# A change to a kernel

A Trainium2 kernel in raw Bass. Each change is traced through the code before it is run; then its result is given, and at the end why.

## The inputs

The reference program's inputs, by name, type and shape:

~~~text
L0_attn_x: float32 [8, 512, 128]
L0_attn_w_qkv: float32 [384, 128]
L0_attn_b_qkv: float32 [384]
L0_attn_w_out: float32 [128, 128]
L0_attn_b_out: float32 [128]
L0_ffn_w_gate: float32 [352, 128]
L0_ffn_w_up: float32 [352, 128]
L0_ffn_w_down: float32 [128, 352]
L1_attn_slope_rate: float32 [8, 1, 1]
L1_attn_qkvu_w: float32 [512, 128]
L1_attn_qkvu_b: float32 [512]
L1_attn_out_w: float32 [128, 128]
L1_attn_out_b: float32 [128]
L1_attn_theta: float32 [8, 1, 16]
L1_ffn_w_gate: float32 [352, 128]
L1_ffn_w_up: float32 [352, 128]
L1_ffn_w_down: float32 [128, 352]
L2_attn_Wq: float32 [128, 128]
L2_attn_Wk: float32 [128, 128]
L2_attn_Wv: float32 [128, 128]
L2_attn_Wo: float32 [128, 128]
L2_attn_pek: float32 [257, 8]
L2_attn_pev: float32 [257, 8]
L2_ffn_wqkv: float32 [2, 128, 1536]
L2_ffn_q_scale: float32 [2, 64]
L2_ffn_k_scale: float32 [2, 64]
L2_ffn_wo: float32 [2, 512, 128]
L2_ffn_ln_g: float32 [2, 128]
L2_ffn_ln_b: float32 [2, 128]
L2_ffn_w1: float32 [2, 128, 682]
L2_ffn_b1: float32 [2, 682]
L2_ffn_w2: float32 [2, 341, 128]
L2_ffn_b2: float32 [2, 128]
L3_attn_wq: float32 [128, 128]
L3_attn_bq: float32 [128]
L3_attn_wu: float32 [128, 128]
L3_attn_bu: float32 [128]
L3_ffn_router_w: float32 [8, 128]
L3_ffn_w1: float32 [8, 128, 512]
L3_ffn_w2: float32 [8, 512, 128]
~~~

## The kernel

This version passes the check below. Parts that the changes do not touch are left out, as marked.

~~~python
from contextlib import ExitStack
import numpy as np
import concourse.bass as bass
from concourse import mybir
F32 = mybir.dt.float32
BF16 = mybir.dt.bfloat16
I32 = mybir.dt.int32
U32 = mybir.dt.uint32
ALU = mybir.AluOpType
ACT = mybir.ActivationFunctionType
AX = mybir.AxisListType
P = 128
B, S, D = 8, 512, 128
NT = B * S // P
TB = S // P
# ... lines 16 to 20 left out
LQ = 64
# ... lines 22 to 36 left out
    def sb(self, name, shape, dt=F32):
        return self.stack.enter_context(self.nc.sbuf_tensor(f"{self.stage}_{name}", shape, dt))
    def ps(self, name, shape, dt=F32):
# ... lines 40 to 97 left out
        loaded = s.sem("loaded")
# ... lines 99 to 107 left out
        mean, var, t1, rstd = (s.sb(n, [P, NT]) for n in ("mean", "var", "t1", "rstd"))
        ring = s.sb("ring", [P, 2, TB, P])
        pt = s.ps("pt", [P, 2, TB * P])
        var_ready, sd_ready = s.sem("var_ready"), s.sem("sd_ready")
# ... lines 112 to 195 left out
        loaded = [s.sem("loaded0"), s.sem("loaded1")]
        turned, copied = s.sem("turned"), s.sem("copied")
# ... lines 198 to 219 left out
def softmax_heads(nc, stage, ident, qd3, kd3, out_d, mode, masks=None, extra=None, vall=None, skew=None):
# ... lines 221 to 224 left out
    with Scope(nc, stage) as s:
# ... lines 226 to 231 left out
        PTS = s.sb("PTS", [P, 2, 4, NPT, S])
# ... lines 233 to 242 left out
        scores_ready, max_ready, probs_ready = s.sem("scores_ready"), s.sem("max_ready"), s.sem("probs_ready")
        pt_ready, pt_by_dve, pt_by_act = s.sem("pt_ready"), s.sem("pt_by_dve"), s.sem("pt_by_act")
        v_read, v_ready, vr_ready = s.sem("v_read"), s.sem("v_ready"), s.sem("vr_ready")
        pv_done, o_copied = s.sem("pv_done"), s.sem("o_copied")
# ... lines 247 to 249 left out
            RS = s.sb("RS", [P, 4, TB, P])
            PB = s.sb("PB", [P, 2, TB, P])
# ... lines 252 to 608 left out
        normed, y_ready, added = s.sem("normed"), s.sem("y_ready"), s.sem("added")
# ... lines 610 to 672 left out
        v_ready, v_copied = s.sem("v_ready"), s.sem("v_copied")
# ... lines 674 to 743 left out
def turned_attention(nc, stage, X, qd3, kd3, od, rd, w, bias, ident_bf, full, scale=1.0, vall=None, fixed=None,
                     mask=None, sel=None):
    KA = KR6 + (4 if fixed is not None else 0)
    KX = KA + MROWS
    with Scope(nc, stage) as s:
        QS, KS = s.sb("QS", [P, 2, 8 * S], BF16), s.sb("KS", [P, 2, 8 * S], BF16)
        PTS = s.sb("PTS", [P, 2, 4, TB, S])
# ... lines 751 to 759 left out
        loaded = [s.sem("loaded0"), s.sem("loaded1")]
        k_loaded, k_grouped = [s.sem("k_loaded0"), s.sem("k_loaded1")], s.sem("k_grouped")
        fixed_loaded, init_done = s.sem("fixed_loaded"), s.sem("init_done")
        scores_ready, max_ready, hilo = s.sem("scores_ready"), s.sem("max_ready"), s.sem("hilo")
        mt_ready, mt_copied = s.sem("mt_ready"), s.sem("mt_copied")
        mt_loaded = [s.sem("mt_loaded0"), s.sem("mt_loaded1")]
        st_ready, probs_ready, pv_done, o_copied = s.sem("st_ready"), s.sem("probs_ready"), s.sem("pv_done"), s.sem("o_copied")
# ... lines 767 to 772 left out
        normed, y_ready, added = s.sem("normed"), s.sem("y_ready"), s.sem("added")
# ... lines 774 to 787 left out
        END = 32 * (B - 1) + 54
# ... lines 789 to 798 left out
        def freed(kind, k):
            return {"s": max_ready, "m": mt_copied, "v": vr_ready, "y": added}[kind], k + 1
# ... lines 801 to 950 left out
            def scores(a):
                T, i = a // 8, a % 8
                p, j = i // 4, i % 4
                b, g = T // 4, q_cols(T % 4, p)
                if a % 32 == 0:
                    pe.wait_ge(loaded[b % 2], 16 * 2 * (b // 2 + 1))
                    if full:
                        pe.wait_ge(k_grouped, b + 1)
                    else:
                        pe.wait_ge(k_loaded[b % 2], 16 * 2 * (b // 2 + 1))
                w = width(j)
                both = slot("s", a)
                for par in range(2):
                    out = both[:, par, :]
                    x, y = (KS, QS) if full else (QS, KS)
                    last = pe.matmul(out[:, 0:w], cols(x, KA, b % 2, par, g, j * P, P), cols(y, KA, b % 2, par, g, 0, w),
                                     start=True, stop=full, skip_group_check=True)
                    if mask is not None:
                        rows = slice(64 * par, 64 * par + 64)
                        for v in range(2):
                            last = pe.matmul(out[:, w - P:w], mask[1][rows, v, :], mask[0][rows, v, :], start=False, stop=(v == 1),
                                             skip_group_check=True)
                last.then_inc(scores_ready, 1)
            def attend(n):
                T, kb = n // 4, n % 4
                pe.wait_ge(probs_ready, 2 * (8 * T + 2 * kb + 2))
                if kb == 0:
                    pe.wait_ge(vr_ready, T + 1)
                    if T >= 1:
                        pe.wait_ge(o_copied, T)
                q0 = 0 if full else kb * P
                for h in range(4):
                    last = pe.matmul(o_ps[32 * h:32 * h + 32, q0:S], VR[:, T % 2, h, kb, :], PTS[:, T % 2, h, kb, q0:S],
                                     start=(kb == 0), stop=(kb == TB - 1), skip_group_check=True)
                last.then_inc(pv_done, 1)
# ... lines 986 to 1089 left out
def bcast(ap, n):
    return bass.AP(ap.tensor, ap.offset, [list(d) for d in ap.ap] + [[0, n]])
# ... lines 1092 to 1099 left out
    dve.tensor_reduce(sc, blocks(x), AX.X, ALU.max, apply_absolute_value=True)
# ... lines 1101 to 1125 left out
        loaded, rounded, turned, copied = s.sem("loaded"), s.sem("rounded"), s.sem("turned"), s.sem("copied")
# ... lines 1127 to 1166 left out
        ht_ready, hqt_ready, y_ready, y_added = (s.sem(n) for n in ("ht_ready", "hqt_ready", "y_ready", "y_added"))
# ... lines 1168 to 1236 left out
def newton_rstd(dve, rstd, var, t):
    dve.tensor_tensor(t, rstd, rstd, ALU.mult)
    dve.drain()
    dve.tensor_tensor(t, t, var, ALU.mult)
    dve.drain()
    dve.tensor_scalar(t, t, -0.5, 1.5, ALU.mult, ALU.add)
    dve.drain()
    return dve.tensor_tensor(rstd, rstd, t, ALU.mult)
def linear_attention(nc, stage, X, XNT, ident, c, slope, theta, bias, out_bias, WT, WO):
    with Scope(nc, stage) as s:
# ... lines 1247 to 1259 left out
        KT = s.sb("KT", [P, 2, TB, P])
# ... lines 1261 to 1263 left out
        OB, UO, UT, SQ = s.sb("OB", [P, TB * P]), s.sb("UO", [P, TB * P]), s.sb("UT", [P, TB * P]), s.sb("SQ", [P, P])
# ... lines 1265 to 1397 left out
        def _(pe):
            pe.wait_ge(tables_b, 1)
            pe.sem_inc(vu_ready, 1)
            def batch(i, u):
# ... lines 1402 to 1407 left out
                for j in range(TB):
                    dst = vu_ps[:, j // 2, (j % 2) * 256:(j % 2) * 256 + 256]
# ... lines 1410 to 1434 left out
                for g in range(2):
                    pe.wait_ge(ed_ready, HL * b + 4 * g + 4)
                    for j in range(TB):
                        c0 = j * P + g * 64
# ... lines 1439 to 1456 left out
def relative_tables(nc, stage, ident, pek, pev, skew_base, skew_d, rel_k, rel_v):
    with Scope(nc, stage) as s:
# ... lines 1459 to 1464 left out
        loaded, less_far, turned, split, stored, stacked = (
            s.sem(n) for n in ("loaded", "less_far", "turned", "split", "stored", "stacked"))
# ... lines 1467 to 1501 left out
NE, EF = 8, 512
# ... lines 1503 to 1507 left out
def route(nc, stage, XNT, routerT, c, COEF):
    with Scope(nc, stage) as s:
# ... lines 1510 to 1552 left out
        def _(dve):
            def step(ins):
# ... lines 1555 to 1567 left out
            for k, v in enumerate((v1, v2)):
# ... lines 1569 to 1572 left out
                dve.tensor_tensor(OHs[k][:], iota, bcast(idx[:], NE), ALU.is_equal).then_inc(onehot_ready, 1)
# ... lines 1574 to 1593 left out
def experts(nc, stage, X, XNT, COEF, W1, W2):
    NF = EF // P
    with Scope(nc, stage) as s:
# ... lines 1597 to 1601 left out
        def _(pe):
            def up(b, e):
                for f in range(NF):
# ... lines 1605 to 1607 left out
                    pe.matmul(h_ps[:, f, :], W1[:, e, f * P:(f + 1) * P], XNT[:, ds(b * S, S)], start=True, stop=True).then_inc(h_ready, 1)
# ... lines 1609 to 1628 left out
        def _(act):
            def batch(b):
                for e in range(NE):
# ... lines 1632 to 1634 left out
                    for f in range(NF):
                        act.wait_ge(h_ready, NF * n + f + 1)
                        act.activation(HT[:, e % 2, f, :], h_ps[:, f, :], ACT.Gelu).then_inc(h_gelu, 1)
# ... lines 1638 to 1641 left out
        def _(dve):
            cf = COEF[:].rearrange("p t e -> p (t e)")
            with dve.Fori(0, B) as b:
                for e in range(NE):
                    dve.wait_ge(y_ready, NE * b + e + 1)
                    for j in range(TB):
                        xs = X[:, ds(4 * b + j, 1), :].rearrange("p a f -> p (a f)")
                        last = dve.scalar_tensor_tensor(xs, y_ps[:, e % 2, j * P:(j + 1) * P], cf[:, ds((4 * b + j) * NE + e, 1)], xs,
                                                        ALU.mult, ALU.add)
                    last.then_inc(y_added, 1)
                    dve.drain()
LOCH = 8
LHID = 341
LINNER = LOCH * 64
# ... lines 1656 to 1668 stand in the diff
        V = s.sb("V", [P, 2, TB, 2, LINNER])
        NRM, RN, NT1 = s.sb("NRM", [P, TB, 2, LOCH]), s.sb("RN", [P, TB, 2, LOCH]), s.sb("NT1", [P, TB, 2, LOCH])
        QT, KT = s.sb("QT", [P, 4, S]), s.sb("KT", [P, 4, LQ + S])
# ... lines 1672 to 1686 stand in the diff
        def heads(a):
            return a.rearrange("p (h d) -> p h d", h=LOCH)
        def over_heads(a, lo, n):
            return bass.AP(a.tensor, a.offset + lo, [list(a.ap[0]), [0, LOCH], [1, n]])
        def at(t, d):
            v = (t - d) // PERIOD
            return v if (t - d) % PERIOD == 0 and 0 <= v < NV else None
# ... lines 1694 to 1723 stand in the diff
                for q in range(4):
                    for blk in range(2):
                        for par in range(2):
                            r = slice(64 * par, 64 * par + 64)
                            last = pe.matmul(both[64 * blk:64 * blk + 64, par, q * P:(q + 1) * P],
# ... lines 1729 to 1744 stand in the diff
                pe.wait_ge(m["pt_dve"], n + 1)
                for q in range(4):
                    for blk in range(2):
                        for par in range(2):
                            h = 2 * q + par
                            last = pe.matmul(out[64 * par:64 * par + 64, q * P + LQ * blk:q * P + LQ * blk + LQ],
# ... lines 1751 to 1827 stand in the diff
                    last.then_inc(m["yt_ready"], 1)
        @block.sync
        def _(sp):
            loads = []
            for n in range(2):
                loads += [(WQKV[:, n, :], w["wqkv"][n]), (WO[:, n], w["wo"][n].rearrange("(c p) f -> p c f", p=P)), (W1[:, n, :], w["w1"][n]),
                          (B2[:, n:n + 1], column(w["b2"][n])), (GB[:, n, 0:1], column(w["ln_g"][n])), (GB[:, n, 1:2], column(w["ln_b"][n]))]
                for k, (c0, r) in enumerate(LCHUNKS):
                    loads += [(W2[0:r, n, k, :], w["w2"][n][c0:c0 + r, :])]
                    for i in range(2):
                        loads += [(B1[0:r, n, i, k:k + 1], column(w["b1"][n][i * LHID + c0:i * LHID + c0 + r]))]
            for dst, src in loads:
                sp.dma_start(dst, src).then_inc(m["loaded"], 16)
            sp.wait_ge(m["loaded"], 16 * len(loads))
# ... lines 1842 to 1848 stand in the diff
                        sp.wait_ge(m["o_ready"], TB * (v - 1))
                    sp.dma_start(V[64:P, v % 2, :, 1, :], V[0:64, v % 2, :, 0, :]).then_inc(v_shifted[v % 2], 16)
                    sp.dma_start(V[0:64, v % 2, 1:TB, 1, :], V[64:P, v % 2, 0:TB - 1, 0, :]).then_inc(v_shifted[v % 2], 16)
        @block.gpsimd
        def _(pool):
            pool.memset(HT[:], 0.0)
            pool.memset(KT[:], 0.0)
# ... lines 1856 to 1861 stand in the diff
            for t in range(END):
                v = at(t, 0)
                if v is not None:
                    if v >= 1:
                        pool.wait_ge(m["q_ready"], 12 * v)
                    if v >= B:
                        pool.wait_ge(m["y_done"], v - B + 1)
                    y = stream(v)
                    pool.tensor_copy(HT[0:64, :], y[0:64, :])
# ... lines 1871 to 1891 stand in the diff
                        pool.wait_ge(m["ce_ready"], v)
# ... lines 1893 to 1926 stand in the diff
                            if v >= 1:
                                dve.wait_ge(m["qkt_ready"], 2 * (TB * (v - 1) + j) + i + 1)
                            dve.tensor_tensor(heads(QK[:, j, i, :]), heads(raw), over_heads(TAB[:, v // B, i, 0, j, :], 0, 64), ALU.mult)
                            if n >= 2:
                                dve.wait_ge(m["added"], n - 1)
                            for half in range(2):
                                o, r = 32 * half, 32 - 32 * half
# ... lines 1934 to 1995 stand in the diff
                        to = YT[:, v * S:(v + 1) * S]
                    else:
# ... lines 1998 to 2004 stand in the diff
                    dve.tensor_tensor(x, ps[:, where["x", v], :], x, ALU.add).then_inc(m["x_done"], 1)
            dve.drain()
        @block.scalar
# ... lines 2008 to 2016 stand in the diff
                        if n >= 2:
                            act.wait_ge(m["pt_ready"], n - 1)
                        for h in range(LOCH):
# ... lines 2020 to 2088 stand in the diff
    return v.rearrange("(p a) -> p a", a=1)
def row(v):
    return v.rearrange("(a p) -> a p", a=1)
def token_tiles(a):
    return a.rearrange("b (j p) f -> p (b j) f", p=P)
# ... lines 2094 to 2098 left out
def causal_attention(nc, X, XNT, ident, cst, scratch, i):
    with Scope(nc, "a0") as s:
        W, bias, rows = s.sb("W", [P, 4, P]), s.sb("bias", [P, 2]), s.sb("rows", [1, 2, P])
# ... lines 2102 to 2154 left out
        qd, kd, od, _ = scratch
# ... lines 2156 to 2190 left out
def reshaped_attention(nc, X, XNT, ident, cst, scratch, i):
    with Scope(nc, "a3") as s:
        W, bias = s.sb("W", [P, 2, P]), s.sb("bias", [P, 1])
# ... lines 2194 to 2207 left out
def expert_layer(nc, X, XNT, ident, cst, i):
    with Scope(nc, "f3") as s:
        W1, W2 = s.sb("W1", [P, NE, EF]), s.sb("W2", [P, NE, EF // P, P])
# ... lines 2211 to 2218 left out
def network(nc, i, cst, out):
    with Scope(nc, "net") as s:
        X, XN, XNT = s.sb("X", [P, NT, P]), s.sb("XN", [P, NT, P]), s.sb("XNT", [P, B * S])
        ident = s.sb("ident", [P, P])
        turned = (nc.dram_tensor("query_rows_d", (B, KR6, H * S), BF16).ap(),
                  nc.dram_tensor("key_rows_d", (B, KR6, H * S), BF16).ap(),
                  nc.dram_tensor("heads_d", (B, H, HD + 1, S), F32).ap(), nc.dram_tensor("inverse_sums_d", (B, H, S), F32).ap())
# ... lines 2226 to 2267 left out
~~~

## The check

Each version is built for the chip and then run in the instruction-level simulator with its race detector on. The run must end, and the outputs must be finite and agree with the reference within bounds. A version can fail by a data race, a semaphore race, a deadlock, NaN or inf, wrong values, a read of memory that it has not written, or a refusal by the build. The simulator fills memory that was never written with NaN and refuses most reads of bytes that still belong to an earlier tile.

## Change 1, to the kernel above

~~~diff
--- before.py
+++ after.py
@@ -1656,13 +1656,34 @@
 LCHUNKS = [(0, P), (P, P), (2 * P, LHID - 2 * P)]
 NV = 2 * B
 PERIOD = 16
+PROJECT, TURN, ATTEND = 1, 16, 18
+OUT = ATTEND + 6 + 4 * (TB - 1) + 1
+NORM = OUT + 3
+FEED = NORM + 7
+END = PERIOD * (NV - 1) + FEED + 7
+RSQRT = float(0x5F3759DF)
+def rsqrt_seed(dve, y, x):
+    dve.tensor_scalar(y.bitcast(I32), x.bitcast(I32), 1, None, ALU.logical_shift_right)
+    dve.drain()
+    return dve.tensor_scalar(y.bitcast(I32), y.bitcast(I32), -1.0, RSQRT, ALU.mult, ALU.add)
+def rsqrt_steps(eng, y, x, t):
+    for _ in range(3):
+        eng.tensor_tensor(t, y, y, ALU.mult)
+        eng.drain()
+        eng.tensor_tensor(t, t, x, ALU.mult)
+        eng.drain()
+        eng.tensor_scalar(t, t, -0.5, 1.5, ALU.mult, ALU.add)
+        eng.drain()
+        last = eng.tensor_tensor(y, y, t, ALU.mult)
+        eng.drain()
+    return last
 def local_network(nc, stage, X, XNT, YT, ident, c, w):
     with Scope(nc, stage) as s:
         WQKV, WO = s.sb("WQKV", [P, 2, 3 * LINNER]), s.sb("WO", [P, 2, 4, P])
         W1, W2 = s.sb("W1", [P, 2, 2 * LHID]), s.sb("W2", [P, 2, 3, P])
         B1, B2, GB = s.sb("B1", [P, 2, 2, 3]), s.sb("B2", [P, 2]), s.sb("GB", [P, 2, 2])
         TAB = c["TAB"]
-        mean_of = s.sb("mean_of", [P, P])
+        centre, ones, mean_of = s.sb("centre", [P, P]), s.sb("ones", [P, P]), s.sb("mean_of", [P, 1])
         HT = s.sb("HT", [P, S])
         SQ, T2 = s.sb("SQ", [P, 2, LINNER]), s.sb("T2", [P, 2, LINNER])
         QK = s.sb("QK", [P, TB, 2, LINNER])
@@ -1672,15 +1693,15 @@
         MX, SM = s.sb("MX", [P, 2, LOCH]), s.sb("SM", [P, 2, LOCH])
         PB, PT = s.sb("PB", [P, 2, LOCH, P]), s.sb("PT", [P, 2, LOCH, P])
         OT, Y2 = s.sb("OT", [P, 4, S]), s.sb("Y2", [P, S])
-        H2, CE, H2N = s.sb("H2", [P, S]), s.sb("CE", [P, S]), s.sb("H2N", [P, S])
-        VE, RS = s.sb("VE", [P, S]), s.sb("RS", [P, S])
-        GE, FH = s.sb("GE", [P, 2, S]), s.sb("FH", [P, 3, S])
+        H2, VE, H2N = s.sb("H2", [P, S]), s.sb("VE", [P, S]), s.sb("H2N", [P, S])
+        VAR, RS, TN, DIAG = s.sb("VAR", [P, TB]), s.sb("RS", [P, TB]), s.sb("TN", [P, TB]), s.sb("DIAG", [P, TB, P])
+        GE, FH = s.sb("GE", [P, 3, S]), s.sb("FH", [P, 3, S])
         ps = s.ps("ps", [P, 8, S])
-        names = ("loaded", "weights_in", "zeros_made", "ht_ready", "q_ready", "sq_ready", "v_copied", "turned", "reduced", "added",
-                 "nrm_ready", "sd_ready", "rn_ready", "qk_scaled", "qkt_ready", "qkt_copied", "s_ready", "max_ready", "probs_ready",
-                 "normed", "pt_ready", "pt_act", "pt_dve", "o_ready", "o_copied", "wo_ready", "y2_ready", "h2_ready", "mean_ready",
-                 "ce_ready", "cs_ready", "var_ready", "ve_ready", "fsd_ready", "hn_ready", "g_ready", "gelu_ready", "fh_ready",
-                 "f_ready", "y_done", "yt_ready", "x_done")
+        names = ("loaded", "weights_in", "zeros_made", "gain_in", "shift_ready", "shift_in", "ht_ready", "q_ready", "sq_ready", "v_copied",
+                 "turned", "reduced", "added", "seed_ready", "rn_ready", "qk_scaled", "qkt_ready", "qkt_copied", "s_ready", "max_ready",
+                 "probs_ready", "normed", "pt_ready", "pt_act", "pt_dve", "o_ready", "o_copied", "wo_ready", "y2_ready", "h2_ready",
+                 "ce_ready", "cs_ready", "var_ready", "vseed_ready", "diag_ready", "rs_ready", "rs_copied", "hn_ready", "gate_ready", "gelu_ready",
+                 "up_ready", "fh_ready", "f_ready", "y_done", "yt_ready", "x_done")
         m = {n: s.sem(n) for n in names}
         v_shifted = [s.sem("v_shifted0"), s.sem("v_shifted1")]
         block = s.block()
@@ -1694,30 +1715,28 @@
         def stream(v):
             cols = slice(v % B * S, (v % B + 1) * S)
             return XNT[:, cols] if v < B else YT[:, cols]
-        END = PERIOD * (NV - 1) + 52
-        where, holder, turn = {}, {}, [0]
+        where = {}
         def freed(kind, v, a=0, i=0):
             n = 2 * (TB * v + a) + i + 1
-            return {"q": ((m["turned"], n),), "v": ((m["v_copied"], TB * v + a + 1),), "t": ((m["qkt_copied"], n),),
-                    "s": ((m["probs_ready"], TB * v + a + 1),), "pa": ((m["pt_act"], TB * v + a + 1),),
-                    "pd": ((m["pt_dve"], TB * v + a + 1),), "o": ((m["o_copied"], TB * v + a + 1),), "w": ((m["y2_ready"], v + 1),),
-                    "mean": ((m["ce_ready"], v + 1),), "var": ((m["ve_ready"], v + 1),), "gate": ((m["gelu_ready"], 3 * v + a + 1),),
-                    "up": ((m["fh_ready"], 3 * v + a + 1),), "f": ((m["y_done"], v + 1),), "x": ((m["x_done"], v - B + 1),)}[kind]
+            return {"q": (m["turned"], n), "v": (m["v_copied"], TB * v + a + 1), "t": (m["qkt_copied"], n),
+                    "s": (m["probs_ready"], TB * v + a + 1), "pa": (m["pt_act"], TB * v + a + 1),
+                    "pd": (m["pt_dve"], TB * v + a + 1), "o": (m["o_copied"], TB * v + a + 1), "w": (m["y2_ready"], v + 1),
+                    "ce": (m["hn_ready"], v + 1), "var": (m["vseed_ready"], v + 1), "rs": (m["rs_copied"], v + 1),
+                    "gate": (m["gelu_ready"], 3 * v + a + 1), "up": (m["fh_ready"], 3 * v + a + 1),
+                    "f": (m["y_done"], v + 1), "x": (m["x_done"], v - B + 1)}[kind]
         @block.tensor
         def _(pe):
-            def take(n, *key):
-                if n == 2 and turn[0] % 2:
-                    turn[0] += 1
-                for k in range(n):
-                    bank = (turn[0] + k) % 8
-                    for sem, count in freed(*holder[bank]) if bank in holder else ():
-                        pe.wait_ge(sem, count)
-                    holder[bank] = key
-                where[key] = turn[0] % 8
-                turn[0] += n
-                return ps[:, where[key], :] if n == 1 else ps[:, where[key]:where[key] + 2, :]
-            def scores(v, j):
-                both = take(2, "s", v, j)
+            holder, until = {}, [0] * 8
+            def take(n, t, *key):
+                bank = min(range(0, 8, n), key=lambda k: max(until[k:k + n]))
+                for k in range(bank, bank + n):
+                    if k in holder:
+                        pe.wait_ge(*freed(*holder[k]))
+                    holder[k], until[k] = key, t
+                where[key] = bank
+                return ps[:, bank, :] if n == 1 else ps[:, bank:bank + 2, :]
+            def scores(v, j, t):
+                both = take(2, t + 1, "s", v, j)
                 pe.wait_ge(m["qkt_copied"], 2 * (TB * v + j) + 2)
                 for par in range(2):
                     pe.matmul(both[:, par, :], c["ident_bf"][:], c["band"][:, 1 if j == 0 else 0, :], start=True, stop=True)
@@ -1729,16 +1748,16 @@
                                              QT[r, q, j * P + LQ * blk:j * P + LQ * blk + LQ], KT[r, q, j * P + LQ * blk:j * P + LQ * blk + P],
                                              start=False, stop=True, skip_group_check=True)
                 last.then_inc(m["s_ready"], 1)
-            def turn_probs(v, j):
+            def turn_probs(v, j, t):
                 n = TB * v + j
-                halves = take(1, "pa", v, j), take(1, "pd", v, j)
+                halves = take(1, t + 1, "pa", v, j), take(1, t + 1, "pd", v, j)
                 pe.wait_ge(m["normed"], n + 1)
                 for h in range(LOCH):
                     last = pe.transpose(halves[h // 4][:, (h % 4) * P:(h % 4 + 1) * P], PB[:, j % 2, h, :], ident[:])
                 last.then_inc(m["pt_ready"], 1)
-            def attend(v, j):
+            def attend(v, j, t):
                 n = TB * v + j
-                out = take(1, "o", v, j)
+                out = take(1, t + 1, "o", v, j)
                 if j == 0:
                     pe.wait_ge(v_shifted[v % 2], 32 * (v // 2 + 1))
                 pe.wait_ge(m["pt_act"], n + 1)
@@ -1751,77 +1770,89 @@
                                              V[:, v % 2, j, 1 - blk, 64 * h:64 * h + 64], PT[:, j % 2, 4 * par + q, LQ * blk:LQ * blk + LQ],
                                              start=True, stop=True)
                 last.then_inc(m["o_ready"], 1)
-            def project(v, j, i):
-                out = take(1, "v", v, j) if i == 2 else take(1, "q", v, j, i)
+            def project(v, j, i, t):
+                out = take(1, t + 1, "v", v, j) if i == 2 else take(1, t + 1, "q", v, j, i)
                 if j == 0 and i == 0:
                     pe.wait_ge(m["ht_ready"], v + 1)
                 pe.matmul(out, HT[:, j * P:(j + 1) * P], WQKV[:, v // B, i * LINNER:(i + 1) * LINNER], start=True, stop=True).then_inc(m["q_ready"], 1)
-            def turn_qk(v, j, i):
-                out = take(1, "t", v, j, i)
+            def turn_qk(v, j, i, t):
+                out = take(1, t + 1, "t", v, j, i)
                 pe.wait_ge(m["qk_scaled"], 2 * (TB * v + j) + i + 1)
                 for q in range(4):
                     last = pe.transpose(out[:, q * P:(q + 1) * P], QK[:, j, i, q * P:(q + 1) * P], ident[:])
                 last.then_inc(m["qkt_ready"], 1)
             pe.wait_ge(m["weights_in"], 1)
             pe.wait_ge(m["zeros_made"], 1)
+            for n in range(2):
+                for i in range(2):
+                    for k, (c0, r) in enumerate(LCHUNKS):
+                        last = pe.matmul(ps[0:r, 0, 6 * n + 3 * i + k:6 * n + 3 * i + k + 1], W1[:, n, i * LHID + c0:i * LHID + c0 + r], GB[:, n, 1:2],
+                                         start=True, stop=True)
+            last.then_inc(m["shift_ready"], 1)
+            pe.wait_ge(m["gain_in"], 1)
             for t in range(END):
                 for j in range(TB):
-                    v = at(t, 17 + 4 * j)
+                    for i in range(3):
+                        v = at(t, PROJECT + 3 * j + i)
+                        if v is not None:
+                            project(v, j, i, t)
+                for j in range(TB):
+                    v = at(t, ATTEND + 4 * j)
                     if v is not None:
-                        scores(v, j)
-                    v = at(t, 20 + 4 * j)
+                        scores(v, j, t)
+                    v = at(t, ATTEND + 3 + 4 * j)
                     if v is not None:
-                        turn_probs(v, j)
-                    v = at(t, 21 + 4 * j)
+                        turn_probs(v, j, t)
+                    v = at(t, ATTEND + 5 + 4 * j)
                     if v is not None:
-                        attend(v, j)
+                        attend(v, j, t)
                 for j in range(TB):
-                    v = at(t, 1 + 2 * j)
+                    v = at(t, TURN + j)
                     if v is not None:
-                        project(v, j, 0)
-                        project(v, j, 1)
-                    v = at(t, 2 + 2 * j)
-                    if v is not None:
-                        project(v, j, 2)
-                    v = at(t, 13 + j)
-                    if v is not None:
-                        turn_qk(v, j, 0)
-                        turn_qk(v, j, 1)
-                v = at(t, 34)
+                        turn_qk(v, j, 0, t)
+                        turn_qk(v, j, 1, t)
+                v = at(t, OUT)
                 if v is not None:
-                    out = take(1, "w", v)
+                    out = take(1, t + 1, "w", v)
                     pe.wait_ge(m["o_copied"], TB * (v + 1))
                     for q in range(4):
                         last = pe.matmul(out, WO[:, v // B, q, :], OT[:, q, :], start=(q == 0), stop=(q == 3))
                     last.then_inc(m["wo_ready"], 1)
-                v = at(t, 36)
+                v = at(t, NORM)
                 if v is not None:
-                    out = take(1, "mean", v)
+                    out = take(1, t + 6, "ce", v)
                     pe.wait_ge(m["h2_ready"], v + 1)
-                    pe.matmul(out, mean_of[:], H2[:], start=True, stop=True).then_inc(m["mean_ready"], 1)
-                v = at(t, 38)
+                    pe.matmul(out, centre[:], H2[:], start=True, stop=True).then_inc(m["ce_ready"], 1)
+                v = at(t, NORM + 2)
                 if v is not None:
-                    out = take(1, "var", v)
+                    out = take(1, t + 1, "var", v)
                     pe.wait_ge(m["cs_ready"], v + 1)
-                    pe.matmul(out, mean_of[:], VE[:], start=True, stop=True).then_inc(m["var_ready"], 1)
-                v = at(t, 46)
+                    for j in range(TB):
+                        last = pe.matmul(out[:, j:j + 1], VE[:, j * P:(j + 1) * P], mean_of[:], start=True, stop=True)
+                    last.then_inc(m["var_ready"], 1)
+                v = at(t, NORM + 5)
                 if v is not None:
-                    pe.wait_ge(m["hn_ready"], v + 1)
-                    for k, (c0, n) in enumerate(LCHUNKS):
-                        for i, kind in enumerate(("gate", "up")):
-                            out = take(1, kind, v, k)
-                            pe.matmul(out[0:n], W1[:, v // B, (1 - i) * LHID + c0:(1 - i) * LHID + c0 + n], H2N[:],
-                                      start=True, stop=True).then_inc(m["g_ready"], 1)
-                v = at(t, 48)
+                    out = take(1, t + 1, "rs", v)
+                    pe.wait_ge(m["diag_ready"], v + 1)
+                    pe.matmul(out, ones[:], DIAG[:].rearrange("p j f -> p (j f)"), start=True, stop=True).then_inc(m["rs_ready"], 1)
+                for step, kind in ((FEED, "gate"), (FEED + 1, "up")):
+                    v = at(t, step)
+                    if v is not None:
+                        pe.wait_ge(m["hn_ready"], v + 1)
+                        for k, (c0, n) in enumerate(LCHUNKS):
+                            out = take(1, t + 1, kind, v, k)
+                            cols = (LHID if kind == "gate" else 0) + c0
+                            pe.matmul(out[0:n], W1[:, v // B, cols:cols + n], H2N[:], start=True, stop=True).then_inc(m[f"{kind}_ready"], 1)
+                v = at(t, FEED + 3)
                 if v is not None:
-                    out = take(1, "f", v)
+                    out = take(1, t + 1, "f", v)
                     pe.wait_ge(m["fh_ready"], 3 * (v + 1))
                     for k, (c0, n) in enumerate(LCHUNKS):
                         last = pe.matmul(out, W2[0:n, v // B, k, :], FH[0:n, k, :], start=(k == 0), stop=(k == 2))
                     last.then_inc(m["f_ready"], 1)
-                v = at(t, 50)
+                v = at(t, FEED + 5)
                 if v is not None and v >= B:
-                    out = take(1, "x", v)
+                    out = take(1, t + 1, "x", v)
                     pe.wait_ge(m["y_done"], v + 1)
                     for j in range(TB):
                         last = pe.transpose(out[:, j * P:(j + 1) * P], Y2[:, j * P:(j + 1) * P], ident[:])
@@ -1842,7 +1873,7 @@
             sp.sem_inc(m["weights_in"], 1)
             sp.wait_ge(m["zeros_made"], 1)
             for t in range(END):
-                v = at(t, 10)
+                v = at(t, PROJECT + 13)
                 if v is not None:
                     sp.wait_ge(m["v_copied"], TB * (v + 1))
                     if v >= 2:
@@ -1856,6 +1887,8 @@
             pool.memset(H2[:], 0.0)
             pool.memset(V[0:64, :, 0, 1, :], 0.0)
             pool.memset(mean_of[:], 1.0 / D)
+            pool.memset(ones[:], 1.0)
+            pool.tensor_scalar(centre[:], ident[:], -1.0 / D, None, ALU.add)
             pool.drain()
             pool.sem_inc(m["zeros_made"], 1)
             pool.drain()
@@ -1871,21 +1904,24 @@
                     pool.tensor_copy(HT[64:P, 1:S], y[64:P, 0:S - 1]).then_inc(m["ht_ready"], 1)
                     pool.drain()
                 for j in range(TB):
-                    v = at(t, 2 + 2 * j)
+                    for i in range(2):
+                        v = at(t, PROJECT + 3 * j + i + 2)
+                        if v is not None:
+                            pool.wait_ge(m["turned"], 2 * (TB * v + j) + i + 1)
+                            pool.tensor_tensor(QK[:, j, i, :], QK[:, j, i, :], T2[:, i, :], ALU.add).then_inc(m["added"], 1)
+                            pool.drain()
+                v = at(t, TURN - 2)
+                if v is not None:
+                    pool.wait_ge(m["seed_ready"], v + 1)
+                    rsqrt_steps(pool, RN[:], NRM[:], NT1[:]).then_inc(m["rn_ready"], 1)
+                for j in range(TB):
+                    v = at(t, TURN - 1 + j)
                     if v is not None:
                         for i in range(2):
-                            n = 2 * (TB * v + j) + i + 1
-                            pool.wait_ge(m["turned"], n)
-                            pool.tensor_tensor(QK[:, j, i, :], QK[:, j, i, :], T2[:, i, :], ALU.add).then_inc(m["added"], 1)
+                            last = pool.tensor_tensor(heads(QK[:, j, i, :]), heads(QK[:, j, i, :]), bcast(RN[:, j, i, :], 64), ALU.mult)
+                            last.then_inc(m["qk_scaled"], 1)
                             pool.drain()
-                    v = at(t, 12 + j)
-                    if v is not None:
-                        if j == 0:
-                            pool.wait_ge(m["rn_ready"], v + 1)
-                        for i in range(2):
-                            pool.tensor_tensor(heads(QK[:, j, i, :]), heads(QK[:, j, i, :]), bcast(RN[:, j, i, :], 64), ALU.mult).then_inc(m["qk_scaled"], 1)
-                            pool.drain()
-                v = at(t, 35)
+                v = at(t, NORM - 1)
                 if v is not None:
                     pool.wait_ge(m["y2_ready"], v + 1)
                     if v >= 1:
@@ -1893,34 +1929,31 @@
                     pool.tensor_copy(H2[0:64, :], Y2[0:64, :])
                     pool.tensor_copy(H2[64:P, 1:S], Y2[64:P, 0:S - 1]).then_inc(m["h2_ready"], 1)
                     pool.drain()
+                v = at(t, NORM + 4)
+                if v is not None:
+                    pool.wait_ge(m["vseed_ready"], v + 1)
+                    rsqrt_steps(pool, RS[:], VAR[:], TN[:])
+                    if v >= 1:
+                        pool.wait_ge(m["rs_ready"], v)
+                    each = bass.AP(ident[:].tensor, ident[:].offset, [list(ident[:].ap[0]), [0, TB], [1, P]])
+                    pool.tensor_tensor(DIAG[:], each, bcast(RS[:], P), ALU.mult).then_inc(m["diag_ready"], 1)
+                    pool.drain()
         @block.vector
         def _(dve):
             dve.wait_ge(m["weights_in"], 1)
+            dve.wait_ge(m["shift_ready"], 1)
+            for k, (c0, n) in enumerate(LCHUNKS):
+                b = B1[0:n].rearrange("p n i k -> p (n i) k")[:, :, k]
+                dve.tensor_tensor(b, b, ps[0:n, 0, 0:12].rearrange("p (a k) -> p a k", k=3)[:, :, k], ALU.add)
+            for n in range(2):
+                last = dve.tensor_scalar(W1[:, n, :], W1[:, n, :], GB[:, n, 0:1], None, ALU.mult)
+            dve.drain()
+            dve.sem_inc(m["gain_in"], 1)
             for t in range(END):
                 for j in range(TB):
-                    v = at(t, 17 + 4 * j)
-                    if v is not None:
-                        dve.wait_ge(m["s_ready"], TB * v + j + 1)
-                        bank = where["s", v, j]
-                        dve.tensor_reduce(MX[:, j % 2, :], ps[:, bank:bank + 2, :].rearrange("p a (h k) -> p (a h) k", h=4), AX.X, ALU.max,
-                                          negate=True).then_inc(m["max_ready"], 1)
-                    v = at(t, 19 + 4 * j)
-                    if v is not None:
-                        dve.wait_ge(m["probs_ready"], TB * v + j + 1)
-                        dve.reciprocal(SM[:, j % 2, :], SM[:, j % 2, :])
-                        dve.drain()
-                        dve.tensor_tensor(PB[:, j % 2, :, :], PB[:, j % 2, :, :], bcast(SM[:, j % 2, :], P), ALU.mult).then_inc(m["normed"], 1)
-                    v = at(t, 20 + 4 * j)
-                    if v is not None:
-                        n = TB * v + j
-                        dve.wait_ge(m["pt_ready"], n + 1)
-                        if n >= 2:
-                            dve.wait_ge(m["o_ready"], n - 1)
-                        dve.tensor_copy(PT[:, j % 2, 4:8, :], ps[:, where["pd", v, j], :].rearrange("p (q t) -> p q t", q=4)).then_inc(m["pt_dve"], 1)
-                for j in range(TB):
-                    v = at(t, 1 + 2 * j)
-                    if v is not None:
-                        for i in range(2):
+                    for i in range(2):
+                        v = at(t, PROJECT + 3 * j + i + 1)
+                        if v is not None:
                             n = 2 * (TB * v + j) + i
                             raw = ps[:, where["q", v, j, i], :]
                             dve.wait_ge(m["sq_ready"], n + 1)
@@ -1934,62 +1967,65 @@
                                 last = dve.tensor_tensor(heads(T2[:, i, :])[:, :, o:o + 32], heads(raw)[:, :, r:r + 32],
                                                          over_heads(TAB[:, v // B, i, 1, j, :], o, 32), ALU.mult)
                             last.then_inc(m["turned"], 1)
-                    v = at(t, 2 + 2 * j)
+                            if v >= 1 and n % (2 * TB) == 0:
+                                dve.wait_ge(m["rn_ready"], v)
+                            dve.tensor_reduce(NRM[:, j, i, :], heads(SQ[:, i, :]), AX.X, ALU.add).then_inc(m["reduced"], 1)
+                for j in range(TB):
+                    v = at(t, ATTEND + 2 + 4 * j)
                     if v is not None:
-                        for i in range(2):
-                            n = 2 * (TB * v + j) + i + 1
-                            dve.wait_ge(m["sq_ready"], n)
-                            dve.tensor_reduce(NRM[:, j, i, :], heads(SQ[:, i, :]), AX.X, ALU.add).then_inc(m["reduced"], 1)
-                v = at(t, 10)
+                        dve.wait_ge(m["probs_ready"], TB * v + j + 1)
+                        dve.reciprocal(SM[:, j % 2, :], SM[:, j % 2, :])
+                        dve.drain()
+                        dve.tensor_tensor(PB[:, j % 2, :, :], PB[:, j % 2, :, :], bcast(SM[:, j % 2, :], P), ALU.mult).then_inc(m["normed"], 1)
+                    v = at(t, ATTEND + 4 + 4 * j)
+                    if v is not None:
+                        n = TB * v + j
+                        dve.wait_ge(m["pt_ready"], n + 1)
+                        if n >= 2:
+                            dve.wait_ge(m["o_ready"], n - 1)
+                        dve.tensor_copy(PT[:, j % 2, 4:8, :], ps[:, where["pd", v, j], :].rearrange("p (q t) -> p q t", q=4)).then_inc(m["pt_dve"], 1)
+                    v = at(t, ATTEND + 4 * j)
+                    if v is not None:
+                        dve.wait_ge(m["s_ready"], TB * v + j + 1)
+                        bank = where["s", v, j]
+                        dve.tensor_reduce(MX[:, j % 2, :], ps[:, bank:bank + 2, :].rearrange("p a (h k) -> p (a h) k", h=4), AX.X, ALU.max,
+                                          negate=True).then_inc(m["max_ready"], 1)
+                v = at(t, TURN - 2)
                 if v is not None:
                     dve.drain()
-                    dve.tensor_scalar(NRM[:], NRM[:], 1e-24, None, ALU.max).then_inc(m["nrm_ready"], 1)
-                v = at(t, 11)
-                if v is not None:
-                    dve.wait_ge(m["sd_ready"], v + 1)
-                    dve.reciprocal(RN[:], RN[:])
+                    dve.tensor_scalar(NRM[:], NRM[:], 1e-24, None, ALU.max)
                     dve.drain()
-                    newton_rstd(dve, RN[:], NRM[:], NT1[:])
-                    dve.drain()
-                    dve.sem_inc(m["rn_ready"], 1)
-                v = at(t, 34)
+                    if v >= 1:
+                        dve.wait_ge(m["qk_scaled"], 2 * TB * v)
+                    rsqrt_seed(dve, RN[:], NRM[:]).then_inc(m["seed_ready"], 1)
+                v = at(t, OUT + 1)
                 if v is not None:
                     dve.wait_ge(m["wo_ready"], v + 1)
                     if v >= B + 1:
                         dve.wait_ge(m["yt_ready"], v - B)
                     dve.tensor_tensor(Y2[:], ps[:, where["w", v], :], stream(v), ALU.add).then_inc(m["y2_ready"], 1)
-                v = at(t, 36)
-                if v is not None:
-                    dve.wait_ge(m["mean_ready"], v + 1)
-                    dve.tensor_tensor(CE[:], H2[:], ps[:, where["mean", v], :], ALU.subtract).then_inc(m["ce_ready"], 1)
-                v = at(t, 38)
+                v = at(t, NORM + 3)
                 if v is not None:
                     dve.wait_ge(m["var_ready"], v + 1)
-                    dve.tensor_scalar(VE[:], ps[:, where["var", v], :], 1e-5, None, ALU.add).then_inc(m["ve_ready"], 1)
-                v = at(t, 43)
+                    if v >= 1:
+                        dve.wait_ge(m["diag_ready"], v)
+                    dve.tensor_scalar(VAR[:], ps[:, where["var", v], 0:TB], 1e-5, None, ALU.add)
+                    dve.drain()
+                    rsqrt_seed(dve, RS[:], VAR[:]).then_inc(m["vseed_ready"], 1)
+                v = at(t, NORM + 6)
                 if v is not None:
-                    dve.wait_ge(m["fsd_ready"], v + 1)
-                    dve.reciprocal(RS[:], RS[:])
-                    dve.drain()
-                v = at(t, 44)
-                if v is not None:
-                    newton_rstd(dve, RS[:], VE[:], GE[:, 0, :])
-                    dve.drain()
-                    dve.tensor_tensor(CE[:], CE[:], RS[:], ALU.mult)
-                    dve.drain()
-                    if v >= 1:
-                        dve.wait_ge(m["g_ready"], 6 * v)
-                    dve.tensor_scalar(H2N[:], CE[:], GB[:, v // B, 0:1], GB[:, v // B, 1:2], ALU.mult, ALU.add).then_inc(m["hn_ready"], 1)
-                v = at(t, 47)
+                    dve.wait_ge(m["rs_copied"], v + 1)
+                    dve.tensor_tensor(H2N[:], ps[:, where["ce", v], :], H2N[:], ALU.mult).then_inc(m["hn_ready"], 1)
+                v = at(t, FEED + 2)
                 if v is not None:
                     for k, (c0, n) in enumerate(LCHUNKS):
                         dve.wait_ge(m["gelu_ready"], 3 * v + k + 1)
-                        dve.wait_ge(m["g_ready"], 6 * v + 2 * k + 2)
+                        dve.wait_ge(m["up_ready"], 3 * v + k + 1)
                         if v >= 1 and k == 0:
                             dve.wait_ge(m["f_ready"], v)
-                        dve.scalar_tensor_tensor(FH[0:n, k, :], ps[0:n, where["up", v, k], :], B1[0:n, v // B, 0, k:k + 1], GE[0:n, k % 2, :],
+                        dve.scalar_tensor_tensor(FH[0:n, k, :], ps[0:n, where["up", v, k], :], B1[0:n, v // B, 0, k:k + 1], GE[0:n, k, :],
                                                  ALU.add, ALU.mult).then_inc(m["fh_ready"], 1)
-                v = at(t, 48)
+                v = at(t, FEED + 4)
                 if v is not None:
                     dve.wait_ge(m["f_ready"], v + 1)
                     if v < B:
@@ -1998,7 +2034,7 @@
                         dve.wait_ge(m["h2_ready"], v + 1)
                         to = Y2[:]
                     dve.scalar_tensor_tensor(to, ps[:, where["f", v], :], B2[:, v // B:v // B + 1], Y2[:], ALU.add, ALU.add).then_inc(m["y_done"], 1)
-                v = at(t, 50)
+                v = at(t, FEED + 6)
                 if v is not None and v >= B:
                     dve.wait_ge(m["yt_ready"], v - B + 1)
                     x = X[:, TB * (v - B):TB * (v - B + 1), :].rearrange("p j f -> p (j f)")
@@ -2008,9 +2044,52 @@
         def _(act):
             act.wait_ge(m["weights_in"], 1)
             act.wait_ge(m["zeros_made"], 1)
+            act.wait_ge(m["gain_in"], 1)
             for t in range(END):
                 for j in range(TB):
-                    v = at(t, 18 + 4 * j)
+                    for i in range(2):
+                        v = at(t, PROJECT + 3 * j + i + 1)
+                        if v is not None:
+                            n = 2 * (TB * v + j) + i
+                            act.wait_ge(m["q_ready"], 12 * v + 3 * j + i + 1)
+                            if n >= 2:
+                                act.wait_ge(m["reduced"], n - 1)
+                            act.activation(SQ[:, i, :], ps[:, where["q", v, j, i], :], ACT.Square).then_inc(m["sq_ready"], 1)
+                for j in range(TB):
+                    v = at(t, ATTEND + 4 + 4 * j)
+                    if v is not None:
+                        n = TB * v + j
+                        act.wait_ge(m["pt_ready"], n + 1)
+                        if n >= 2:
+                            act.wait_ge(m["o_ready"], n - 1)
+                        act.activation(PT[:, j % 2, 0:4, :], ps[:, where["pa", v, j], :].rearrange("p (q t) -> p q t", q=4), ACT.Copy).then_inc(m["pt_act"], 1)
+                    v = at(t, ATTEND + 6 + 4 * j)
+                    if v is not None:
+                        n = TB * v + j
+                        act.wait_ge(m["o_ready"], n + 1)
+                        if v >= 1 and j == 0:
+                            act.wait_ge(m["wo_ready"], v)
+                        act.activation(OT[:, :, j * P:(j + 1) * P], ps[:, where["o", v, j], :].rearrange("p (q t) -> p q t", q=4), ACT.Copy
+                                       ).then_inc(m["o_copied"], 1)
+                for j in range(TB):
+                    v = at(t, PROJECT + 3 * j + 3)
+                    if v is not None:
+                        act.wait_ge(m["q_ready"], 12 * v + 3 * j + 3)
+                        if v >= 2:
+                            act.wait_ge(m["o_ready"], TB * (v - 1))
+                            act.wait_ge(v_shifted[v % 2], 32 * (v // 2))
+                        act.activation(V[:, v % 2, j, 0, :], ps[:, where["v", v, j], :], ACT.Copy).then_inc(m["v_copied"], 1)
+                    v = at(t, TURN + 1 + j)
+                    if v is not None:
+                        for i in range(2):
+                            n = 2 * (TB * v + j) + i
+                            act.wait_ge(m["qkt_ready"], n + 1)
+                            if v >= 1:
+                                act.wait_ge(m["s_ready"], TB * (v - 1) + min(j + 1, TB - 1) + 1)
+                            dst = KT[:, :, LQ + j * P:LQ + (j + 1) * P] if i else QT[:, :, j * P:(j + 1) * P]
+                            act.activation(dst, ps[:, where["t", v, j, i], :].rearrange("p (q t) -> p q t", q=4), ACT.Copy).then_inc(m["qkt_copied"], 1)
+                for j in range(TB):
+                    v = at(t, ATTEND + 1 + 4 * j)
                     if v is not None:
                         n = TB * v + j
                         act.wait_ge(m["max_ready"], n + 1)
@@ -2020,69 +2099,25 @@
                             last = act.activation(PB[:, j % 2, h, :], ps[:, where["s", v, j] + h // 4, (h % 4) * P:(h % 4 + 1) * P],
                                                   ACT.Exp, bias=MX[:, j % 2, h:h + 1], accum_out=SM[:, j % 2, h:h + 1])
                         last.then_inc(m["probs_ready"], 1)
-                    v = at(t, 20 + 4 * j)
-                    if v is not None:
-                        n = TB * v + j
-                        act.wait_ge(m["pt_ready"], n + 1)
-                        if n >= 2:
-                            act.wait_ge(m["o_ready"], n - 1)
-                        act.activation(PT[:, j % 2, 0:4, :], ps[:, where["pa", v, j], :].rearrange("p (q t) -> p q t", q=4), ACT.Copy).then_inc(m["pt_act"], 1)
-                    v = at(t, 21 + 4 * j)
-                    if v is not None:
-                        n = TB * v + j
-                        act.wait_ge(m["o_ready"], n + 1)
-                        if v >= 1 and j == 0:
-                            act.wait_ge(m["wo_ready"], v)
-                        act.activation(OT[:, :, j * P:(j + 1) * P], ps[:, where["o", v, j], :].rearrange("p (q t) -> p q t", q=4), ACT.Copy
-                                       ).then_inc(m["o_copied"], 1)
-                for j in range(TB):
-                    v = at(t, 1 + 2 * j)
-                    if v is not None:
-                        for i in range(2):
-                            n = 2 * (TB * v + j) + i
-                            act.wait_ge(m["q_ready"], 12 * v + 3 * j + i + 1)
-                            if n >= 2:
-                                act.wait_ge(m["reduced"], n - 1)
-                            act.activation(SQ[:, i, :], ps[:, where["q", v, j, i], :], ACT.Square).then_inc(m["sq_ready"], 1)
-                    v = at(t, 2 + 2 * j)
-                    if v is not None:
-                        act.wait_ge(m["q_ready"], 12 * v + 3 * j + 3)
-                        if v >= 2:
-                            act.wait_ge(m["o_ready"], TB * (v - 1))
-                            act.wait_ge(v_shifted[v % 2], 32 * (v // 2))
-                        act.activation(V[:, v % 2, j, 0, :], ps[:, where["v", v, j], :], ACT.Copy).then_inc(m["v_copied"], 1)
-                    v = at(t, 13 + j)
-                    if v is not None:
-                        for i in range(2):
-                            n = 2 * (TB * v + j) + i
-                            act.wait_ge(m["qkt_ready"], n + 1)
-                            if v >= 1:
-                                act.wait_ge(m["s_ready"], TB * (v - 1) + min(j + 1, TB - 1) + 1)
-                            dst = KT[:, :, LQ + j * P:LQ + (j + 1) * P] if i else QT[:, :, j * P:(j + 1) * P]
-                            act.activation(dst, ps[:, where["t", v, j, i], :].rearrange("p (q t) -> p q t", q=4), ACT.Copy).then_inc(m["qkt_copied"], 1)
-                v = at(t, 11)
-                if v is not None:
-                    act.wait_ge(m["nrm_ready"], v + 1)
-                    if v >= 1:
-                        act.wait_ge(m["qk_scaled"], 2 * TB * v)
-                    act.activation(RN[:], NRM[:], ACT.Sqrt).then_inc(m["sd_ready"], 1)
-                v = at(t, 37)
+                v = at(t, NORM + 1)
                 if v is not None:
                     act.wait_ge(m["ce_ready"], v + 1)
-                    act.activation(VE[:], CE[:], ACT.Square).then_inc(m["cs_ready"], 1)
-                v = at(t, 43)
+                    if v >= 1:
+                        act.wait_ge(m["var_ready"], v)
+                    act.activation(VE[:], ps[:, where["ce", v], :], ACT.Square).then_inc(m["cs_ready"], 1)
+                v = at(t, NORM + 6)
                 if v is not None:
-                    act.wait_ge(m["ve_ready"], v + 1)
-                    act.activation(RS[:], VE[:], ACT.Sqrt).then_inc(m["fsd_ready"], 1)
-                v = at(t, 47)
+                    act.wait_ge(m["rs_ready"], v + 1)
+                    if v >= 1:
+                        act.wait_ge(m["up_ready"], 3 * v)
+                    act.activation(H2N[:], ps[:, where["rs", v], :], ACT.Copy).then_inc(m["rs_copied"], 1)
+                v = at(t, FEED + 1)
                 if v is not None:
+                    if v >= 1:
+                        act.wait_ge(m["fh_ready"], 3 * v)
                     for k, (c0, n) in enumerate(LCHUNKS):
-                        act.wait_ge(m["g_ready"], 6 * v + 2 * k + 1)
-                        if k == 2:
-                            act.wait_ge(m["fh_ready"], 3 * v + 1)
-                        elif v >= 1:
-                            act.wait_ge(m["fh_ready"], 3 * v)
-                        act.activation(GE[0:n, k % 2, :], ps[0:n, where["gate", v, k], :], ACT.Gelu, bias=B1[0:n, v // B, 1, k:k + 1]).then_inc(m["gelu_ready"], 1)
+                        act.wait_ge(m["gate_ready"], 3 * v + k + 1)
+                        act.activation(GE[0:n, k, :], ps[0:n, where["gate", v, k], :], ACT.Gelu, bias=B1[0:n, v // B, 1, k:k + 1]).then_inc(m["gelu_ready"], 1)
 CONSTANTS = ("ident", "causal", "alibi_q", "alibi_k", "band", "tril_incl", "ones", "tok_idx", "head_blocks", "quarter",
              "skew_base", "part_sum", "expert_idx", "mask_k", "mask_q", "sel", "rot_qc", "rot_qs", "rot_kc", "rot_ks")
 def column(v):
~~~

### Trace

1. Hunks in order.
- Constants: PROJECT=1, TURN=16, ATTEND=18, OUT=37, NORM=40, FEED=47, END=16·15+54=294; new `rsqrt_seed`, `rsqrt_steps`.
- Buffers: `centre`, `ones`, `mean_of` [P,1], `VAR`, `RS`, `TN`, `DIAG`, `GE` [P,3,S]; new semaphores.
- `freed`, `take`: bank chosen by smallest `until`; one wait per holder.
- PE: B1-shift matmuls into bank 0, `shift_ready`, `gain_in`; new schedule; "ce", "var", "rs" banks; `gate_ready`, `up_ready`.
- SP: shift at step 14.
- Pool: `ones`, `centre`; adds, `rsqrt_steps` on RN and RS, scaling, DIAG.
- DVE: B1 and W1 folding; NRM reduce moved; seeds; H2N product.
- ACT: reordered; Square of "ce", copy of "rs" into H2N, Gelu into `GE[0:n, k]`.

2. The module-level END: `turned_attention` assigns its own local `END`, so it is untouched. The local one in `local_network` is removed.

3. Prologue on PE and DVE. Twelve matmuls write `ps[0:r, 0, col]`, col=6n+3i+k; k=2 writes 85 partitions. DVE reads `[0:n]` of column set k, with n=85 for k=2, and B1 was loaded over the same rows. Every read byte is written. The `start=True` clears bits, not data. W1 is scaled after `shift_ready`, which rides on the last matmul; PE waits `gain_in` after the drain before reusing bank 0. ACT waits `gain_in` for B1. Closed.

4. Pool prologue: `centre` reads `ident`, a parameter filled by earlier stages; the drain precedes `zeros_made`, which PE waits on.

5. Deadlock test. Each producer must sit at an earlier step, or earlier in a compatible order within the step. The "q" bank: project at t, Square at t+1, DVE turn at t+1, `until`=t+1. A take at t+1 of such a bank would wait on `turned`, which needs only Square (first in ACT's step) and Pool's `added` n−1 (step 3j+i+3 for the previous j, earlier). "pa"/"pd" are freed at ATTEND+4 = t+1, "o" at ATTEND+6 = t+1, "ce" at NORM+6 = t+6. The choice of the smallest `until` prefers banks released earlier. At residue 1 the takes are project, attend and two turns with "ce" free, so singles fit. The pair for scores at residues 2, 6, 10, 14 is the tightest; no cycle emerges from the printed order.

6. NRM and RN. DVE at step 14 (TURN−2): the last reduce (j=3, i=1) is at step 12; drain, max, drain, seed. Pool waits `seed_ready`, which orders the max too through the drain. The next stream's first reduce waits `rn_ready` v at n%8==0. The seed overwrite of RN waits `qk_scaled` 8v, incremented at steps 15–18 of v−1. Pool's scaling at 15+j follows its adds (last at step 13) with drains. Ordered so far.

7. `rsqrt_steps(pool, RN, NRM, NT1).then_inc(m["rn_ready"], 1)`: the increment is attached to `last` after a drain has been traced; the instruction object still carries it. Each step is separated by `eng.drain()`, so Pool's own read-after-write is fenced.

8. Seed arithmetic. `logical_shift_right` by 1 on I32 views, then `-1.0, RSQRT` mult/add with I32 in and out. The Trainium skill, "VectorE: DVE Perf Modes", states integer operands are converted to fp32, exact below 2^24. Values near 2^29–2^30 round by up to 32–64 units, a relative seed error near 1e-5, negligible against 3.4%. Three Newton steps: 3.4e-2 → 1.7e-3 → 4.6e-6 → fp32 rounding. With NRM=1e-24, y≈1e12, y²=1e24, finite. Whether the builder accepts the integer immediate `1` is not in the printed lines.

9. Layer norm algebra. `centre`=I−1/D is symmetric, so "ce" = H2 − mean over partitions. Column j of "var" is the per-token mean of VE for block j; DVE reads only `0:TB`, all written. DIAG[p,j,f]=ident[p,f]·RS[p,j]; `ones`ᵀ·DIAG gives RS[f,j] on all partitions. H2N = ce·rstd; gain folded into W1 rows, bias W1ᵀb computed before scaling and added to B1. Column 6n+3i+k matches a=(n i). The values agree.

10. The "ce" bank, read by ACT (step 41) and DVE (step 46). DVE waits `rs_copied` v+1, from ACT's later instruction, and through rs_ready ← diag_ready ← vseed_ready ← var_ready ← cs_ready. No collision. Freed by `hn_ready`.

11. H2 overwrite waits `ce_ready` v, now incremented by PE, the only remaining H2 reader. VE overwrite waits `var_ready` v. VAR and RS overwrite wait `diag_ready` v, which follows Pool's steps. DIAG overwrite waits `rs_ready` v. H2N overwrite by ACT waits `up_ready` 3v, and through PE order follows `hn_ready` v. GE waits `fh_ready` 3v. Each closes.

12. The "q" bank has two readers: Square, then DVE after `sq_ready` n+1; `turned` frees it. SQ overwrite waits `reduced` n−1. T2 overwrite waits `added` n−1. QK overwrite waits `qkt_ready` 2(4(v−1)+j)+i+1: turn of v−1 at step 16+j, against the DVE write at 16+2+3j+i. Earlier in every case.

13. MX[:, j%2]. DVE's max for n has no wait of its own on `probs_ready`. In DVE order, normalising of n−1 (waits `probs_ready` n) precedes; for n=4v, step 18, normalising of (v−1,3) was at step 32−16=16. So Exp of n−2 is done. SM: Exp n waits `pt_ready` n−1, which follows `normed` n−1. PB likewise.

14. KT/QT copy at 17+j waits `s_ready` of (v−1, min(j+1,3)), at step ≤30−16=14 relative. Scores(v,0) at 18 waits `qkt_copied` 8v+2, copied at 17. Fine.

15. Y2. DVE writes at 38, Pool reads at 39. For v≥B, DVE writes Y2 in place at 51 after `h2_ready`; PE transposes at 52; the next write at 38+16=54 waits `yt_ready`. For v<B, the read at 51 precedes the write at 54 on DVE with the `dve.drain()` of the normalising at step 52 between. The write at 54 versus Pool's read at 39: `y_done` v needs f_ready, downstream of `h2_ready` v, already observed by DVE.

16. HT for v≥B waits `y_done` v−B+1, long past. V overwrite at 16·2+4=36 waits `o_ready` 4(v−1): attend(v−2,3) at step 35. One step of margin, ordered. OT copy at 16+24=40 waits `wo_ready` at 37. SP shift at 14 follows the V copy at 13; attend starts at 23.

17. DVE same-engine neighbours: the prologue's three B1 adds touch disjoint k; the W1 scale is independent. The reduce after the T2 writes touches other buffers. PT copy waits `o_ready` n−1, attend at an earlier step. Last step used is FEED+6=53, 240+53=293 < 294. SBUF: CE and RS shrink 4 KiB, GE, DIAG, `centre`, `ones` grow about 4.5 KiB net of `mean_of`; small.

18. No step found a certain fault. Residual risks, in order: a same-step cycle through `take` on a score pair, a race the detector sees on Pool's shared RN/RS/NRM, a builder refusal of the integer seed. The riskiest new access is DVE's seed overwriting RN, closed by `dve.wait_ge(m["qk_scaled"], 2 * TB * v)`. The forecast is a pass.

Verdict before the run: it passes the check (chance of passing: 62 in 100).

### Result

The version passed the check. It also gave the right result on a Trainium2 chip.

## Why change 1 passed

A near version read memory that it had not written, or went out of bounds:

~~~text
RuntimeError: Attempt to read data for sbuf tensor f2_run_B1 (id: 128) accessed memory that's potentially conflicting with
  - a1_run_QF (line 38, 
~~~

From that version to this one:

~~~diff
--- before.py
+++ after.py
@@ -1943,5 +1943,7 @@
             dve.wait_ge(m["weights_in"], 1)
             dve.wait_ge(m["shift_ready"], 1)
-            dve.tensor_tensor(B1[:].rearrange("p n i k -> p (n i k)"), B1[:].rearrange("p n i k -> p (n i k)"), ps[:, 0, 0:12], ALU.add)
+            for k, (c0, n) in enumerate(LCHUNKS):
+                b = B1[0:n].rearrange("p n i k -> p (n i) k")[:, :, k]
+                dve.tensor_tensor(b, b, ps[0:n, 0, 0:12].rearrange("p (a k) -> p a k", k=3)[:, :, k], ALU.add)
             for n in range(2):
                 last = dve.tensor_scalar(W1[:, n, :], W1[:, n, :], GB[:, n, 0:1], None, ALU.mult)
~~~

The most fragile spot is the new DVE prologue that folds the layer-norm bias into `B1`. `LCHUNKS` ends in a chunk of 341 − 256 = 85 rows, and the SP load fills only `B1[0:r, n, i, k:k + 1]`. For k=2, partitions 85 to 127 of `B1` are never written in this stage. The PE prologue likewise writes only `ps[0:r, 0, ...]` in columns 6n+3i+k.

The rule comes from the message and the check: most reads of bytes that still belong to an earlier tile are refused. The near version added `ps[:, 0, 0:12]` to all of `B1[:]` over 128 partitions. That read took in 43 unloaded partitions in the four k=2 columns, and the simulator stopped on `f2_run_B1` in conflict with `a1_run_QF`, whose bytes likely still lay there.

This version loops over `LCHUNKS` with `b = B1[0:n]...[:, :, k]` and `ps[0:n, 0, 0:12]...[:, :, k]`, so each add covers exactly the rows that the load and the matmuls wrote. The starting kernel was safe because it read only `B1[0:n, v // B, 0, k:k + 1]` and its Gelu counterpart. Those later readers never use rows 85 to 127 of the k=2 columns, so the near fault was likely harmless on a chip (not run). This version gave the right result on the chip.

The trace in hindsight. Step 3 decided it: the reads of `B1` and bank 0 matched the 85 written rows, the line the near version lacked.

False: step 5, "At residue 1 the takes are project, attend and two turns": attend falls at residues 3, 7, 11 and 15; at residue 1 stand one project, the two takes of `turn_probs` (step 33) and the two turns of step 17, five takes. Step 5 also says that `turned` needs only Square and `added`: DVE first waits `qkt_ready` of the stream before, from an earlier PE step.

Step 5 did not enumerate the banks. Steps 11, 13 and 16 leaned on waits in unchanged context; step 4 on left-out lines filling `ident`. The pass settles the cycle through `take`, Pool's RN/RS/NRM sharing and the integer seed.

To carry over. When a change adds an elementwise update to a buffer loaded in chunks with a short last chunk, compare the partition range of the new read with the range each load and matmul wrote, chunk by chunk.
